# A change to a kernel

A Trainium2 kernel in raw Bass. Each change is traced through the code before it is run; then its result is given, and at the end why.

## The inputs

From the reference program:

~~~python
kernel_name = 'mk_adaln_d1_jaxref_r4_0b277d'
~~~

The reference program's inputs, by name, type and shape:

~~~text
L0_attn_x: float32 [2, 2048, 256]
L0_attn_W_q: float32 [256, 256]
L0_attn_b_q: float32 [256]
L0_attn_W_k: float32 [256, 256]
L0_attn_b_k: float32 [256]
L0_attn_W_v: float32 [256, 256]
L0_attn_b_v: float32 [256]
L0_attn_W_o: float32 [256, 256]
L0_attn_b_o: float32 [256]
L0_attn_W_s: float32 [256, 256]
L0_ffn_router_w: float32 [256, 8]
L0_ffn_router_b: float32 [8]
L0_ffn_w1: float32 [8, 256, 1024]
L0_ffn_b1: float32 [8, 1024]
L0_ffn_w2: float32 [8, 1024, 256]
L0_ffn_b2: float32 [8, 256]
L0_c: float32 [2, 256]
L0_wmod: float32 [256, 1536]
~~~

## The kernel

This version passes the check below. Parts that the changes do not touch are left out, as marked.

~~~python
from contextlib import ExitStack
import concourse.bass as bass
from concourse import mybir
F32 = mybir.dt.float32
BF16 = mybir.dt.bfloat16
F32R = mybir.dt.float32r
I32 = mybir.dt.int32
U32 = mybir.dt.uint32
ALU = mybir.AluOpType
ACT = mybir.ActivationFunctionType
AX = mybir.AxisListType
P = 128
NB = 2
T = 2048
D = 256
KD = D // P
H = 16
HD = D // H
G = NB * H
KT = T // P
NT = NB * KT
CH = 512
CT = CH // P
NCH = T // CH
EPS = 1e-5
SCALE = float(HD) ** -0.5
# ... lines 27 to 32 left out
SCORE_BANKS = 3
PIECES = 2
PAIRS_Q = (0, 0, 1)
PAIRS_K = (0, 1, 0)
KROWS = HD * len(PAIRS_Q)
MROWS = KROWS + PIECES
HALF = 64
NBUF = 3
PAD = 192
HALVES = 2
TH = T // HALVES
UNITS = G * HALVES
STEPS = UNITS * KT
STRIP = TH // 4
QT = TH // P
LEAD = 8
# ... lines 49 to 60 stand in the diff
PLAIN = 2
TAKEN = 2 * CAP
TOPBIT = 29
class Link:
    def __init__(self, engine, sem):
        self.engine, self.sem = engine, sem
        self.base, self.round, self.per, self.n = 0, 0, 0, 0
    def loop(self, reg, per):
        self.base += self.n
        self.round, self.per, self.n = reg, per, 0
    def end(self, rounds):
        assert self.n == self.per, (self.n, self.per)
        self.base += rounds * self.per
        self.round, self.per, self.n = 0, 0, 0
    def __call__(self, ins):
        ins.then_inc(self.sem, 1)
        self.n += 1
        self.engine.wait_ge(self.sem, self.base + self.round * self.per + self.n)
def adaln_moe_block(nc, x, w_q, b_q, w_k, b_k, w_v, b_v, w_o, b_o, w_s, router_w, router_b,
                    w1, b1, w2, b2, c, w_mod, out):
    ctx = ExitStack()
    with ctx:
# ... lines 83 to 87 left out
        q_parts = nc.dram_tensor("q_parts", (PIECES, D, NB * T + PAD), F32, kind="Internal").ap()
        k_parts = nc.dram_tensor("k_parts", (PIECES, D, NB * T + PAD), F32, kind="Internal").ap()
        m_dram = nc.dram_tensor("m_rows", (UNITS, PIECES, 2, CH), F32, kind="Internal").ap()
        r_dram = nc.dram_tensor("inverse_sums", (G // HG * HALVES, HG, TH), F32, kind="Internal").ap()
        o_dram = nc.dram_tensor("o_rows", (UNITS, P, STRIP), F32, kind="Internal").ap()
        h2_dram = nc.dram_tensor("h2_rows", (NB * T, D), F32, kind="Internal").ap()
        ps = ctx.enter_context(nc.psum_tensor("ps", [P, 8 * 512], F32))
        def bank(i, n=1):
            return ps[:, i * 512:(i + n) * 512]
# ... lines 97 to 114 left out
        ao = sb("ao", [P, NB * KD, T])
        qp = sb("qp", [P, NBUF, T // 2], F32R)
        kp = sb("kp", [P, NBUF, T], F32R)
        pt = sb("pt", [P, PTS, TH])
        v_st = sb("v_st", [P, NBUF, KT, 32])
        pmax = sb("pmax", [P, 2, 2 * KT])
# ... lines 121 to 123 left out
        o_sb = sb("o_sb", [P, 2, STRIP])
        sums_c = sb("sums_c", [P, HALVES, TH // HD])
        stage_a = sb("stage_a", [P, 2, CT * D])
        stage_b = sb("stage_b", [P, 2, CT * D])
        inv = stage_a[:].rearrange("p s (a t) -> p (s a t)", t=TH)
        wo_sb = stage_b[:, 0, 2 * D:4 * D].rearrange("p (k n) -> p k n", k=KD)
        bo_row = stage_b[:, 1, 2 * D:3 * D]
        x_all = ao[:, :, :].rearrange("p a b -> p (a b)").rearrange("p (t d) -> p t d", d=D)
        h_t = [pt[:, 2 * i, :].rearrange("p (k t) -> p k t", k=KD) for i in range(2)]
# ... lines 133 to 149 left out
        operands_in = [sem(f"operands_in{u}") for u in range(NBUF)]
# ... lines 151 to 153 left out
        def load_rows(sp, u, rows, cols, r):
            i, j = PAIRS_Q[r], PAIRS_K[r]
            for half in range(2):
                at = HALF * half + r * HD
                chunks_of_half = q_parts[i, rows, cols].rearrange("r (c f t) -> f r c t", f=2, t=CH)
                sp.dma_start(qp[at:at + HD, u, :].bitcast(F32).rearrange("r (c t) -> r c t", t=CH),
                             chunks_of_half[half]).then_inc(operands_in[u], 16)
                sp.dma_start(kp[at:at + HD, u, :].bitcast(F32), k_parts[j, rows, cols]).then_inc(operands_in[u], 16)
        def place_maxima(sp, u):
            h, f = divmod(u, HALVES)
# ... lines 164 to 168 left out
            for half in range(2):
                at = HALF * half + KROWS
                sp.dma_start(qp[at:at + PIECES, h % NBUF, f * CH:(f + 1) * CH].bitcast(F32),
# ... lines 172 to 180 left out
        def fill_group(pe, n, slot):
            u, k = divmod(n, KT)
            h, f = divmod(u, HALVES)
            r, a, c = h % NBUF, f * (QT // 2) + k // NCH, k % NCH
            for half in range(2):
                rows = slice(HALF * half, HALF * half + KROWS)
                last = nc.tensor.matmul(slot[:, half * CH:(half + 1) * CH], qp[rows, r, a * P:(a + 1) * P],
                                        kp[rows, r, c * CH:(c + 1) * CH], start=True, stop=True)
            last.then_inc(groups_full, 1)
        def reduce_group(dve, v, n, slot):
            u, k = divmod(n, KT)
# ... lines 192 to 194 left out
            if k == KT - 1:
# ... lines 196 to 206 left out
        xb = with_x.enter_context(nc.sbuf_tensor("xb", [P, NT, D], F32))
        side = xb[:].rearrange("p t d -> p (t d)")
        side_used = 0
        def on_side(rows, *shape):
# ... lines 211 to 214 left out
            at, side_used = side_used, side_used + n
            names = ["a", "b", "c"][:len(shape)]
            spread = " ".join(names)
            return side[0:rows, at:at + n].rearrange(f"p ({spread}) -> p {spread}", **dict(zip(names, shape)))
# ... lines 219 to 226 left out
        minus = on_side(2, CH)
        parts = [pt[:, i, :].rearrange("p (s t) -> p s t", s=PIECES) for i in (4, 5, 1, 3)]
# ... lines 229 to 242 left out
        PIECE_TILES = ((0, CT), (CT, 2 * CT), (2 * CT, KT), (KT, NT))
# ... lines 244 to 246 left out
        scores_full, scores_out = sem("scores_full"), sem("scores_out")
# ... lines 248 to 261 left out
        def project_sp(sp):
# ... lines 263 to 276 left out
            def store_unit(n, u):
                sp.wait_ge(low_done, n * 4 + (u + 1))
                dst, rows = (q_parts, k_parts)[u // 2], (u % 2) * P
                sp.dma_start(dst[:, rows:rows + P, n * CH:(n + 1) * CH].rearrange("s p t -> p s t"),
                             parts[u]).then_inc(stored[u], 16)
            def place_first_queries(n):
                half, c = n % 2, n // 2
                for r, i in enumerate(PAIRS_Q):
                    at = HALF * half + r * HD
                    sp.dma_start(qp[at:at + HD, 0, c * CH:(c + 1) * CH].bitcast(F32),
                                 parts[0][0:HD, i, :]).then_inc(stored[0], 16)
            def place_first_keys(n):
                for r, j in enumerate(PAIRS_K):
                    for half in range(2):
                        at = HALF * half + r * HD
                        sp.dma_start(kp[at:at + HD, 0, n * CH:(n + 1) * CH].bitcast(F32),
                                     parts[2][0:HD, j, :]).then_inc(stored[2], 16)
            sp.wait_ge(minus_set, 1)
            for u in range(NBUF):
                for half in range(2):
                    at = HALF * half + KROWS
                    sp.dma_start(kp[at:at + PIECES, u, :].bitcast(F32).rearrange("r (c t) -> r c t", t=CH),
                                 minus.unsqueeze(1).broadcast_to([PIECES, NCH, CH])).then_inc(minus_in, 16)
            for n in range(chunks):
                if n == chunks - 1:
                    place_maxima(sp, 0)
                for u in range(4):
# ... lines 304 to 308 left out
                    if n in (NCH, NCH + 1) and u > 0:
# ... lines 310 to 313 left out
                        load_rows(sp, head, slice(head * HD, (head + 1) * HD), slice(0, T), u - 1)
        def project_pool(pool):
            nc.gpsimd.iota(iota_i[:], pattern=[[1, P]], base=P, channel_multiplier=-1).then_inc(iota_done, 1)
            nc.gpsimd.memset(v_st[:, :, :, HD:32], 0.0).then_inc(link_pool_sem, 1)
            pool.wait_ge(link_pool_sem, 1)
            nc.gpsimd.memset(v_st[:, :, :, HD:HD + 1], 1.0).then_inc(link_pool_sem, 1)
# ... lines 320 to 324 left out
            for n in range(NCH, chunks):
                pool.wait_ge(transposed, n - 1)
                for t in range(CT):
                    at = n * CT + t
                    last = nc.gpsimd.tensor_scalar(stage_a[:, n % 2, t * D:(t + 1) * D], x_all[:, at, :],
                                                   mv[:, at, 0:1], rstd[:, at:at + 1], ALU.subtract, ALU.mult)
                last.then_inc(xn_ready_b, 1)
            split_maxima(pool, nc.gpsimd, 0)
        def project_act(act):
# ... lines 334 to 341 left out
            nc.scalar.activation(c_t[:, 1], c_t[:, 0], ACT.Exp, scale=-1.0).then_inc(exp_c, 1)
# ... lines 343 to 351 left out
            def modulate(n):
# ... lines 353 to 355 left out
                for k in range(KD):
                    nc.scalar.activation(h_t[n % 2][:, k, :], bank(k), ACT.Identity,
                                         bias=mod_col[:, 0, k, n // NCH:n // NCH + 1],
                                         scale=mod_col[:, 1, k, n // NCH:n // NCH + 1]).then_inc(ht_ready, 1)
# ... lines 360 to 366 left out
            for n in range(chunks):
# ... lines 368 to 373 left out
                if n < NB:
                    act.wait_ge(gates_full, n + 1)
                    nc.scalar.copy(mod_row[:, n].rearrange("p m d -> p (m d)"), bank(6, 2)).then_inc(gates_out, 1)
# ... lines 377 to 382 left out
                if n == NCH:
                    act.wait_ge(rstd_ready, 1)
                    nc.scalar.activation(nwt[:, 1, 0:1], nwt[:, 1, 0:1], ACT.Exp, scale=0.0)
        def project_dve(dve):
# ... lines 387 to 407 left out
            def normalise(n):
                if n > 1:
                    dve.wait_ge(transposed, n - 1)
                for t in range(CT):
                    at = n * CT + t
                    last = v.tensor_scalar(stage_a[:, n % 2, t * D:(t + 1) * D], x_all[:, at, :],
                                           mv[:, at, 0:1], rstd[:, at:at + 1], ALU.subtract, ALU.mult)
                last.then_inc(xn_ready, 1)
            def add_bias_v(n, half):
                dve.wait_ge(v_full, n * 2 + half + 1)
                at = n * CT + half * 2
                v.tensor_tensor(v_all[:, at:at + 2, :], v_bank(n, half).rearrange("p (t d) -> p t d", d=D),
# ... lines 420 to 443 left out
            cols = bank(3)[:, 0:2 * KD * NB].rearrange("p (m k b) -> p m k b", m=2, k=KD)
            v.tensor_copy(mod_col[:, 0], cols[:, 0])
            v.tensor_scalar_add(mod_col[:, 1], cols[:, 1], 1.0)
# ... lines 447 to 455 left out
            for n in range(chunks):
# ... lines 457 to 461 left out
                if n == 2:
                    dve.wait_ge(late_full, 1)
                    cols = bank(6)[:, P:P + 2 * KD * NB].rearrange("p (m k b) -> p m k b", m=2, k=KD)
                    v.tensor_copy(mod_col[:, 2], cols[:, 0])
                    v.tensor_scalar_add(mod_col[:, 3], cols[:, 1], 1.0)
                    v.tensor_copy(b1_col[:], bank(6)[:, 0:E * NF]).then_inc(late_out, 1)
                if n == 0:
                    dve.wait_ge(xc_in[2], 16)
                    measure(2 * CT, KT)
                    spread(2)
                    invert_root(2)
                if n == 1:
                    dve.wait_ge(xc_in[3], 16)
                    measure(KT, KT + KT // 2)
                if n == 2:
                    measure(KT + KT // 2, NT)
# ... lines 478 to 486 left out
        def scores(pe, s, half):
            u, kt = divmod(s, KT)
            h, f = divmod(u, HALVES)
            n = s * 2 + half
            if kt == 0 and half == 0:
                pe.wait_ge(maxima_in[u % 2], (u // 2 + 1) * 32)
            if n == 0:
                pe.wait_ge(minus_in, 16 * 2 * NBUF)
            if n == 2:
                pe.wait_ge(low_done, chunks * 4 - 1)
            if n >= SCORE_BANKS:
                pe.wait_ge(scores_out, n - SCORE_BANKS + 1)
            rows = slice(HALF * half, HALF * half + MROWS)
            nc.tensor.matmul(bank(n % SCORE_BANKS), kp[rows, h % NBUF, kt * P:(kt + 1) * P],
                             qp[rows, h % NBUF, f * CH:(f + 1) * CH], start=True, stop=True).then_inc(scores_full, 1)
        def project_pe(pe):
            mm = nc.tensor.matmul
# ... lines 504 to 515 left out
            def unit(n, u):
                at = n * 4 + u
                if at >= 4:
                    pe.wait_ge(low_done, at - 3 if n < NCH else at - 1)
                w = (wqs, wk_sb)[u // 2]
                for k in range(KD):
                    last = mm(unit_bank(n, u), w[:, k, (u % 2) * P:(u % 2 + 1) * P], h_t[n % 2][:, k, :],
                              start=k == 0, stop=k == KD - 1)
                last.then_inc(unit_full, 1)
            def values(n, half):
                at = n * 2 + half
# ... lines 527 to 530 left out
                if at >= 2:
                    pe.wait_ge(v_out, at - 1)
                for t in range(2):
                    for k in range(KD):
                        tok = (half * 2 + t) * P
                        last = mm(v_bank(n, half)[:, t * D:(t + 1) * D], h_t[n % 2][:, k, tok:tok + P],
                                  wv_sb[:, k, :], start=k == 0, stop=k == KD - 1)
                last.then_inc(v_full, 1)
            def gates(b):
# ... lines 540 to 542 left out
                for half in range(2):
                    for k in range(KD):
                        last = mm(bank(6 + half), silu_b[:, k, b, :],
# ... lines 546 to 548 left out
            def columns(m, which, dst):
                for mt in range(KD):
                    for k in range(KD):
                        at = which * D + mt * P
                        last = mm(dst[:, (m * KD + mt) * NB:(m * KD + mt + 1) * NB], wmod_sb[:, k, at:at + P],
# ... lines 554 to 574 left out
            for mt in range(KD):
                for m in range(KD):
                    mm(bank(2)[:, mt:mt + 1], ws_sb[:, m, mt * P:(mt + 1) * P], bq_col[:, m:m + 1],
# ... lines 578 to 583 left out
            for i in range(KD):
                for m in range(KD):
                    last = mm(bank(5)[:, i * D:(i + 1) * D], wqt[:, m, i * P:(i + 1) * P], ws_sb[:, m, :],
# ... lines 587 to 591 left out
            for n in range(chunks):
# ... lines 593 to 603 left out
                    nc.tensor.transpose(bank(6)[:, 0:E * NF], b1_rows[:],
                                        ident[0:E * NF, 0:E * NF]).then_inc(late_full, 1)
                if n + 1 < chunks:
                    turn_chunk(n + 1)
                group_after(n, "t")
                for half in range(2):
                    if n == chunks - 1:
                        scores(pe, 0, half)
                    values(n, half)
                    group_after(n, f"v{half}")
        xb_in, xb_ready = [sem(f"xb_in{b}") for b in range(NB)], sem("xb_ready")
        with nc.Block() as block:
            pv_done, acc_out, v_staged = sem("pv_done"), sem("acc_out"), sem("v_staged")
            o_stored = [sem(f"o_stored{i}") for i in range(2)]
            o_in = [sem(f"o_in{f}") for f in range(HALVES)]
            sums_in = [sem(f"sums_in{f}") for f in range(HALVES)]
            inverse_made, inverse_saved = sem("inverse_made"), sem("inverse_saved")
# ... lines 621 to 633 stand in the diff
                return v.reciprocal(sums_c[:, f, :], sums_c[:, f, :])
            def load_inverse(sp, k, f):
                at = k * HALVES + f
                sp.wait_ge(inverse_made, at + 1)
                sp.dma_start(r_dram[at].rearrange("h (q c) -> (h q) c", q=HD), sums_c[:, f, :]).then_inc(inverse_saved, 16)
                sp.wait_ge(inverse_saved, at * 16 + 16)
                for h in range(HG):
                    sp.dma_start(inv[h * HD:(h + 1) * HD, f * TH:(f + 1) * TH],
                                 r_dram[at, h].partition_broadcast(HD)).then_inc(inverse_in[f], 16)
            def normalise(g, k, f):
                part = ao[:, k, f * TH:(f + 1) * TH]
                return g.tensor_tensor(part, part, inv[:, f * TH:(f + 1) * TH], ALU.mult)
            @block.sync
            def _(sp):
                project_sp(sp)
                def load_next(g):
                    sp.wait_ge(scores_full, (g + 1) * HALVES * KT * 2)
                    if g == 0:
                        for w in range(4):
                            sp.wait_ge(stored[w], stored_by(w, chunks))
                    h = g + NBUF
                    for r in range(len(PAIRS_Q)):
                        load_rows(sp, h % NBUF, slice((h % H) * HD, (h % H + 1) * HD), slice((h // H) * T, (h // H + 1) * T), r)
                def store_output(u):
                    sp.wait_ge(acc_out, u + 1)
                    sp.dma_start(o_dram[u], o_sb[:, u % 2, :]).then_inc(o_stored[u % 2], 16)
# ... lines 660 to 679 stand in the diff
                        sp.wait_ge(normalised, (h // HG - 1) * HALVES + f + 1)
                    load_inverse(sp, h // HG, f)
                for u in range(UNITS):
                    if u > 0:
                        store_output(u - 1)
                    if u + 1 < UNITS:
                        place_maxima(sp, u + 1)
                    if u > 0:
                        load_output(u - 1)
                    if u == 2:
                        sp.wait_ge(v_out, chunks * 2)
                        sp.wait_ge(low_done, chunks * 4)
                    if u in (2, 4):
                        b = u // 2 - 1
                        sp.dma_start(xb[:, b * KT:(b + 1) * KT, :],
                                     x[b].rearrange("(t p) d -> p t d", p=P)).then_inc(xb_in[b], 16)
                    if u > 1 and (u - 2) // HALVES % HG == HG - 1:
                        finish_group(u - 2)
                    if u % HALVES and u // HALVES + NBUF < G:
                        load_next(u // HALVES)
                finish_group(UNITS - 2)
                store_output(UNITS - 1)
                load_output(UNITS - 1)
            @block.gpsimd
            def _(pool):
                project_pool(pool)
                def stage_v(h, r):
# ... lines 707 to 717 stand in the diff
                pool.wait_ge(late_in, 16 * 6)
                pool.wait_ge(gates_out, NB)
                for h in range(NBUF):
                    stage_v(h, h)
                link = links["pool"] = Link(pool, link_pool_sem)
                link.base = 3
                sign, size = (stage_b[:, j, 0:NB * D].rearrange("p (b d) -> p b d", b=NB) for j in range(2))
                for m in (0, 3):
                    gates = mod_row[:, :, m, :]
                    link(g.tensor_scalar(sign, gates, 0.0, 2.0, ALU.is_ge, ALU.mult))
                    link(g.tensor_scalar(sign, sign, -1.0, None, ALU.add))
                    link(g.tensor_tensor(size, gates, sign, ALU.mult))
                    link(g.tensor_scalar(size, size, 0.25, None, ALU.max))
                    link(g.tensor_tensor(gates, size, sign, ALU.mult))
                link(g.tensor_scalar(mod_row[:, :, 2, :], mod_row[:, :, 2, :], 1.0, None, ALU.add))
# ... lines 733 to 736 left out
                link.base, link.n = link.base + link.n, 0
                for u in range(1, UNITS):
                    split_maxima(pool, g, u)
                    if 6 <= u < 6 + 2 * NB:
                        b, half = (u - 6) // 2, KT // 2
                        t = (u - 6) * half
                        pool.wait_ge(xb_in[b], 16)
                        g.tensor_tensor(xb[:, t:t + half, :], xb[:, t:t + half, :],
                                        gbo[:, b:b + 1, :].broadcast_to([P, half, D]), ALU.add).then_inc(xb_ready, 1)
                    if u % HALVES == 0 and u // HALVES - 1 + NBUF < G:
                        restage_v(u // HALVES - 1 + NBUF)
                    done, f = divmod(u - 3, HALVES)
                    if u > 2 and done % HG == HG - 1:
                        normalise_part(done // HG, f)
            @block.scalar
# ... lines 752 to 775 stand in the diff
                project_dve(dve)
# ... lines 777 to 783 stand in the diff
                    done = u - 3
                    if k == AHEAD % KT and done >= 0 and done // HALVES % HG == HG - 1:
                        invert(done)
                    reduce_group(dve, v, n, group_slot(n))
                invert(UNITS - 2)
            @block.tensor
            def _(pe):
                project_pe(pe)
                mm = nc.tensor.matmul
                def next_group(n):
                    u, k = divmod(n, KT)
                    h, f = divmod(u, HALVES)
                    r = h % NBUF
                    if f == 0 and k == 0:
                        pe.wait_ge(operands_in[r], (h // NBUF + (r > 0)) * 16 * loads_of_head)
                    if n == EARLY_GROUPS:
                        pe.wait_ge(low_done, chunks * 4)
# ... lines 801 to 847 stand in the diff
        h2_c = pt[:, 0:4:2, :].rearrange("p s (t d) -> p s t d", d=D)
        w_slots = v_all[:].rearrange("p t d -> p (t d)").rearrange("p (s n) -> p s n", s=2)
        w1_sb = [w_slots[:, s, 0:KD * FF].rearrange("p (k f) -> p k f", k=KD) for s in range(2)]
        w2_sb = [w_slots[:, s, KD * FF:].rearrange("p (f d) -> p f d", f=NF) for s in range(2)]
        w1_v = w1.rearrange("e (k p) f -> e p k f", p=P)
        w2_v = w2.rearrange("e (f p) d -> e p f d", p=P)
        w1_h = [kp[:, s, :].rearrange("p (k f) -> p k f", k=KD) for s in range(2)]
        weights_in = [sem(f"weights_in{s}") for s in range(2)]
        w1_high, w1_low = sem("w1_high"), sem("w1_low")
        def take_w1_high(act, e):
            act.wait_ge(weights_in[e % 2], e // 2 * 32 + 32)
            nc.scalar.copy(w1_h[e % 2], w1_sb[e % 2]).then_inc(w1_high, 1)
        out_stored = sem("out_stored")
        h2_stored = [sem(f"h2_stored{p}") for p in range(2)]
        h2_ready, xn2_ready, rows_turned = (sem(n) for n in ("h2_ready", "xn2_ready", "rows_turned"))
        y_full, y_out = sem("y_full"), sem("y_out")
        h2_turned, h2t_ready, l_full, l_out = sem("h2_turned"), sem("h2t_ready"), sem("l_full"), sem("l_out")
        var2_done, root2_done = sem("var2_done"), sem("root2_done")
        b_of = lambda n: slice(n // NCH, n // NCH + 1)
        with nc.Block() as block:
            @block.sync
            def _(sp):
                for par in range(2):
                    sp.sem_inc(h2_stored[par], 16)
                for e in range(2):
                    sp.dma_start(w1_sb[e], w1_v[e]).then_inc(weights_in[e], 16)
                    sp.dma_start(w2_sb[e], w2_v[e]).then_inc(weights_in[e], 16)
                for n in range(chunks):
                    if n == 2:
                        sp.wait_ge(normalised, G // HG * HALVES - 2)
                        load_inverse(sp, G // HG - 1, 1)
                    rows = slice(n * CT, (n + 1) * CT)
                    sp.wait_ge(y_out, n * 2 + 4)
                    sp.dma_start(out_rows[:, rows, :], xb[:, rows, :]).then_inc(out_stored, 16)
                    sp.wait_ge(h2_ready, n * 2 + 2)
                    sp.dma_start(h2_rows[:, rows, :], h2_c[:, n % 2]).then_inc(h2_stored[n % 2], 16)
                sp.wait_ge(out_stored, 16 * chunks)
                for par in range(2):
                    sp.wait_ge(h2_stored[par], 16 * pairs + 16)
# ... lines 887 to 893 stand in the diff
            def _(act):
                def take_h2(n, par):
                    act.wait_ge(h2_turned, n + 3)
                    act.wait_ge(l_full, n + 1)
                    for k in range(KD):
                        nc.scalar.activation(h2_t[:, par, k, :], bank(4 + k), ACT.Identity,
                                             bias=mod_col[:, 2, k, b_of(n)], scale=mod_col[:, 3, k, b_of(n)]).then_inc(h2t_ready, 1)
                def take_rows(n, par):
                    act.wait_ge(rows_turned, n + 1)
                    act.wait_ge(h2_stored[par], n // 2 * 16 + 16)
                    for half in range(2):
                        nc.scalar.copy(h2_c[:, par, 2 * half:2 * half + 2, :],
                                       bank(half).rearrange("p (t d) -> p t d", d=D)).then_inc(h2_ready, 1)
                def root(n, par):
                    act.wait_ge(var2_done, n + 1)
                    nc.scalar.activation(nwt[:, 1, par * CT:(par + 1) * CT], nwt[:, 0, par * CT:(par + 1) * CT],
# ... lines 910 to 920 left out
            @block.vector
            def _(dve):
# ... lines 923 to 925 left out
                def body(n, par, logits_of):
                    for half in range(2):
                        dve.wait_ge(y_full, n * 2 + (half + 5))
                        rows = xb[:, bass.ds(n * CT + half * 2, 2), :]
                        v.tensor_tensor(rows, bank(2 + half).rearrange("p (t d) -> p t d", d=D), rows,
# ... lines 931 to 939 left out
                    link(last)
                    var, root, tmp = (nwt[:, j, par * CT:(par + 1) * CT] for j in range(3))
                    v.tensor_scalar_add(var, mv[:, par * CT:(par + 1) * CT, 1], EPS).then_inc(var2_done, 1)
                    dve.wait_ge(root2_done, n + 1)
                    newton(v, link, rstd2[:, par, :], var, root, tmp)
                    dve.wait_ge(h2_turned, n + 1)
                    for t in range(CT):
                        last = v.tensor_scalar(xn2[:, par, t, :], xb[:, bass.ds(n * CT + t, 1), :].squeeze(1), mv[:, par * CT + t, 0:1],
                                               rstd2[:, par, t:t + 1], ALU.subtract, ALU.mult)
                    last.then_inc(xn2_ready, 1)
                def take_logits(n, par):
                    dve.wait_ge(l_full, n + 3)
                    v.tensor_tensor(logits[:, bass.ds(n * CT, CT), :],
                                    bank(6 + par)[:, 0:CT * E].rearrange("p (t e) -> p t e", e=E),
                                    rb_row[:].unsqueeze(1).broadcast_to([P, CT, E]), ALU.add).then_inc(l_out, 1)
# ... lines 955 to 961 stand in the diff
                take_logits(chunks - 1, 1)
            @block.tensor
            def _(pe):
                mm = nc.tensor.matmul
                pe.sem_inc(y_full, 4)
                pe.sem_inc(h2_turned, 2)
                pe.sem_inc(l_full, 2)
                def turn(src, b0, done):
                    for k in range(KD):
                        for t in range(CT):
                            last = nc.tensor.transpose(bank(b0 + k)[:, t * P:(t + 1) * P], src[:, t, k * P:(k + 1) * P], ident[:])
                    last.then_inc(done, 1)
                def turn_h2(n, par):
                    pe.wait_ge(xn2_ready, n + 1)
                    pe.wait_ge(h2t_ready, n * 2 + 2)
                    turn(xn2[:, par], 4, h2_turned)
                def project(n):
                    if n >= NCH and n % 2 == 0:
                        pe.wait_ge(normalised, (G // HG - 1) * HALVES + (n - NCH) // 2 + 1)
                    for half in range(2):
                        pe.wait_ge(y_out, n * 2 + half + 1)
                        for t in range(2):
                            at = (n % NCH) * CH + (half * 2 + t) * P
                            for k in range(KD):
                                last = mm(bank(2 + half)[:, t * D:(t + 1) * D], ao[:, n // NCH * KD + k, at:at + P],
                                          wog[:, n // NCH, k, :], start=k == 0, stop=k == KD - 1)
                        last.then_inc(y_full, 1)
                def route(n, par):
                    pe.wait_ge(h2t_ready, n * 2 + 4)
                    pe.wait_ge(l_out, n + 1)
                    for t in range(CT):
                        for k in range(KD):
                            last = mm(bank(6 + par)[:, t * E:(t + 1) * E], h2_t[:, par, k, t * P:(t + 1) * P],
# ... lines 995 to 1016 left out
        with ExitStack() as s2:
# ... lines 1018 to 1068 left out
            with nc.Block() as block:
                @block.gpsimd
# ... lines 1071 to 1100 left out
                @block.scalar
                def _(act):
                    act.wait_ge(exps_in, 1)
                    nc.scalar.activation(logits[:], logits[:], ACT.Exp).then_inc(exps_done, 1)
                @block.vector
                def _(dve):
# ... lines 1107 to 1139 left out
                    link.end(TOPBIT // BITS)
# ... lines 1141 to 1173 left out
                @block.tensor
                def _(pe):
                    mm = nc.tensor.matmul
# ... lines 1177 to 1181 left out
                    with pe.Fori(0, (TOPBIT + 1) // (BITS + 1)) as i:
                        for j in range(BITS + 1):
                            pe.wait_ge(counted, i * (BITS + 1) + (j + 1))
                            mm(bank(1)[:, 0:1], same[:], count[:], start=True, stop=True).then_inc(totalled, 1)
                    for j in range((TOPBIT + 1) // (BITS + 1) * (BITS + 1), TOPBIT + 1):
                        pe.wait_ge(counted, j + 1)
                        mm(bank(1)[:, 0:1], same[:], count[:], start=True, stop=True).then_inc(totalled, 1)
                    pe.wait_ge(masks_done, 1)
                    for m in range(2):
                        for i in range(2):
                            at = (m * 2 + i) * P
                            last = nc.tensor.transpose(bank(2).bitcast(BF16)[:, at:at + P], masks2[:, m, i * P:(i + 1) * P], ident_bf[:])
                    last.then_inc(masks_turned, 1)
                    flat = lambda a: a.rearrange("p e t -> p (e t)")
                    for j, mask in enumerate((masks[:, 1], sel[:])):
                        pe.wait_ge(prefix_in, j + 1)
                        if j == 0:
                            pe.wait_ge(consts, 1)
                            mm(bank(3)[:, 0:E], ones_bf[:], n_gt[:], start=True, stop=True)
                        mm(bank(4 + j)[:, 0:E * NT], ones_bf[:], flat(ahead[:]), start=True, stop=False)
                        mm(bank(4 + j)[:, 0:E * NT], below[:], flat(mask), start=False, stop=True).then_inc(prefix_out, 1)
            gather_at = sb2("gather_at", [P, 2, CC], U32)
            scatter_at = sb2("scatter_at", [P, 2, CC], U32)
            gb_tok = pt[:, 4, :].rearrange("p (c d) -> p c d", c=CC)
            contrib = pt[:, 5, :].rearrange("p (c d) -> p c d", c=CC)
# ... lines 1207 to 1209 left out
            tok_f = [pt[:, e, :].rearrange("p (k t) -> p k t", k=KD) for e in range(PLAIN)]
            hid = ao[:].rearrange("p a b -> p (a b)")[:, 0:NF * CAP].rearrange("p (f t) -> p f t", f=NF)
# ... lines 1212 to 1221 left out
            with nc.Block() as block:
                @block.sync
# ... lines 1224 to 1230 left out
                @block.gpsimd
# ... lines 1232 to 1258 left out
                @block.scalar
                def _(act):
                    act.sem_inc(hid_out, 2)
                    def take_tokens_high(e, par):
                        act.wait_ge(tok_turned, e + 1)
                        for k in range(KD):
                            nc.scalar.copy(tok_h[:, par, k, :], bank(k)).then_inc(tok_high, 1)
                    def take_list(n):
                        act.wait_ge(listed, n * 4 + 6)
                        nc.scalar.copy(list_t[:], bank(6)[:, 0:P]).then_inc(list_out, 1)
# ... lines 1269 to 1282 left out
                @block.vector
# ... lines 1284 to 1347 left out
                @block.tensor
                def _(pe):
                    mm = nc.tensor.matmul
# ... lines 1351 to 1358 left out
                    def sum_list(n, g8):
# ... lines 1360 to 1362 left out
                        for t in range(8):
                            tile = g8 * 8 + t
                            strip = 32 * (t % 4)
                            last = mm(bank(6)[strip:strip + 32, 0:P], placed[:, tile, :], one_hot[:, g8 % 2, t, :],
                                      start=tile < 4, stop=tile >= NT - 4)
                        last.then_inc(listed, 1)
                    def make_list(n):
                        pe.wait_ge(list_out, n + 1)
                        mm(bank(6)[:, 2 * P:2 * P + 2 * CC], list_t[:], weights[:].rearrange("r v c -> r (v c)"),
# ... lines 1372 to 1377 left out
                    def body(e, i, par, more):
# ... lines 1379 to 1385 left out
                        for f in range(NF):
                            pe.wait_ge(hid_out, e * NF + (f + 1))
                            for i, (w, t, k) in enumerate(products):
                                last = mm(bank(2 + f % 2), w[:, k, f * P:(f + 1) * P], t[:, k, :],
# ... lines 1390 to 1398 left out
                        for cc in range(CC):
                            pe.wait_ge(eo_out, e * CC + (CC, 2, 3, CC + 1)[cc])
                            for f in range(NF):
                                last = mm(bank(eo_banks[cc])[:, 0:D], hid[:, f, cc * P:(cc + 1) * P], w2_sb[par][:, f, :],
# ... lines 1403 to 1422 left out
~~~

## The check

Each version is built for the chip and then run in the instruction-level simulator with its race detector on. The run must end, and the outputs must be finite and agree with the reference within bounds. A version can fail by a data race, a semaphore race, a deadlock, NaN or inf, wrong values, a read of memory that it has not written, or a refusal by the build. The simulator fills memory that was never written with NaN and refuses most reads of bytes that still belong to an earlier tile. The race detector takes semaphore waits and drains, with what follows from them, as order. Queue order serves between TensorE's matmuls and transposes, except in the row-tile case below; on another engine it does not order a compute instruction's write after an earlier compute instruction's read, whatever the distance. It also counts as data races, when nothing orders them, two engines on one PSUM bank and 32-partition quadrant, reads included; two matmuls from different row tiles of one tiling mode into one bank and quadrant; and two Pool instructions in which different Q7 cores both read or both write the same 16 partitions, the cores being counted from each operand's start partition. A wait on an engine's compute instruction covers its earlier compute instructions. Most reads of SBUF or PSUM bytes last written under another tensor's name are refused, padding included.

## Change 1, to the kernel above

~~~diff
--- before.py
+++ after.py
@@ -49,12 +49,7 @@
 AHEAD = KT + LEAD
 EARLY = 3
 EARLY_GROUPS = 25
-BLOCK = 3
-DELAY = 2
-UNIT_CHUNKS = 2 * KT
-BLOCKS = -(-UNIT_CHUNKS // BLOCK)
-FIRST_BLOCK = UNIT_CHUNKS - (BLOCKS - 1) * BLOCK
-QB = CH // 4
+LAG = 3
 PTS = 6
 HG = D // HD // KD
 BITS = 7
@@ -621,13 +616,6 @@
             inverse_in = [sem(f"inverse_in{f}") for f in range(HALVES)]
             normalised = sem("normalised")
             acc = bank(7)[:, 0:STRIP]
-            def blocks_until(n):
-                u, c = divmod(n, UNIT_CHUNKS)
-                return u * BLOCKS + (c - FIRST_BLOCK) // BLOCK + 2
-            def chunks_of(block):
-                u, b = divmod(block, BLOCKS)
-                end = u * UNIT_CHUNKS + FIRST_BLOCK + b * BLOCK
-                return range(end - (BLOCK if b else FIRST_BLOCK), end)
             def group_slot(n):
                 return bank(5 - 2 * (n % 2), 2)
             def inverse(v, f):
@@ -660,20 +648,17 @@
                 def load_output(u):
                     g, f = divmod(u, HALVES)
                     rows = slice((g % HG) * HD, (g % HG + 1) * HD)
+                    cols = slice(f * TH, (f + 1) * TH)
                     strips = o_dram[u].rearrange("(j r) c -> r j c", r=32)
                     sp.wait_ge(o_stored[u % 2], (u // 2 + 1) * 16)
-                    for half in range(2):
-                        part = ao[rows, g // HG, f * TH + half * CH:f * TH + (half + 1) * CH]
-                        sp.dma_start(part.rearrange("r (j c) -> r j c", c=QB),
-                                     strips[0:HD, :, half * QB:(half + 1) * QB]).then_inc(o_in[f], 16)
+                    sp.dma_start(ao[rows, g // HG, cols].rearrange("r (j c) -> r j c", c=STRIP),
+                                 strips[0:HD]).then_inc(o_in[f], 16)
                     if g >= HG:
                         sp.wait_ge(inverse_saved, ((g // HG - 1) * HALVES + f + 1) * 16)
                     for j in range(4):
-                        for half in range(2):
-                            at = (g % HG) * HD + half * (HD // 2) + 2 * j
-                            sp.dma_start(sums_c[at:at + 2, f, :],
-                                         strips[HD, j, half * QB:(half + 1) * QB].rearrange("(q c) -> q c", q=2)
-                                         ).then_inc(sums_in[f], 16)
+                        at = (g % HG) * HD + 4 * j
+                        sp.dma_start(sums_c[at:at + 4, f, :],
+                                     strips[HD, j].rearrange("(q c) -> q c", q=4)).then_inc(sums_in[f], 16)
                 def finish_group(u):
                     h, f = divmod(u, HALVES)
                     if h >= HG:
@@ -707,11 +692,11 @@
                     nc.gpsimd.tensor_copy(v_st[:, r, :, 0:HD],
                                           v_all[:, (h // H) * KT:(h // H + 1) * KT, (h % H) * HD:(h % H + 1) * HD]).then_inc(v_staged, 1)
                 def restage_v(h):
-                    pool.wait_ge(pv_done, (h - NBUF + 1) * HALVES * BLOCKS)
+                    pool.wait_ge(pv_done, (h - NBUF + 1) * HALVES * KT)
                     stage_v(h, h % NBUF)
                 g = nc.gpsimd
                 def normalise_part(k, f):
-                    pool.wait_ge(o_in[f], (k + 1) * HG * 32)
+                    pool.wait_ge(o_in[f], (k + 1) * HG * 16)
                     pool.wait_ge(inverse_in[f], (k + 1) * HG * 16)
                     normalise(g, k, f).then_inc(normalised, 1)
                 pool.wait_ge(v_out, NCH * 2)
@@ -752,24 +737,25 @@
             def _(act):
                 project_act(act)
                 def take_output(u):
-                    act.wait_ge(pv_done, (u + 1) * BLOCKS)
+                    act.wait_ge(pv_done, (u + 1) * KT)
                     if u > 1:
                         act.wait_ge(o_stored[u % 2], (u // 2) * 16)
                     nc.scalar.copy(o_sb[:, u % 2, :], acc).then_inc(acc_out, 1)
-                for n in range(STEPS * 2):
-                    if n % UNIT_CHUNKS == BLOCK and n > UNIT_CHUNKS:
-                        take_output(n // UNIT_CHUNKS - 1)
-                    s, half = divmod(n, 2)
-                    if half == 0 and s in (0, 2):
+                for s in range(STEPS):
+                    if s % KT == LAG - 1 and s > KT:
+                        take_output(s // KT - 1)
+                    if s in (0, 2):
                         act.wait_ge(v_full, chunks * 2 - 2 + s)
-                    if half == 0 and s in (1, 3, 4, 5):
+                    if s in (1, 3, 4, 5):
                         w = (2, 3, 0, 1)[(1, 3, 4, 5).index(s)]
                         act.wait_ge(stored[w], stored_by(w, chunks))
                     if s >= PTS:
-                        act.wait_ge(pv_done, blocks_until(n - 2 * PTS))
-                    act.wait_ge(scores_full, n + 1)
-                    nc.scalar.activation(pt[:, s % PTS, half * CH:(half + 1) * CH], bank(n % SCORE_BANKS),
-                                         ACT.Exp, scale=SCALE).then_inc(scores_out, 1)
+                        act.wait_ge(pv_done, s - PTS + 1)
+                    for half in range(2):
+                        n = s * 2 + half
+                        act.wait_ge(scores_full, n + 1)
+                        nc.scalar.activation(pt[:, s % PTS, half * CH:(half + 1) * CH], bank(n % SCORE_BANKS),
+                                             ACT.Exp, scale=SCALE).then_inc(scores_out, 1)
                 take_output(UNITS - 1)
             @block.vector
             def _(dve):
@@ -777,7 +763,7 @@
                 v = nc.vector
                 def invert(u):
                     h, f = divmod(u, HALVES)
-                    dve.wait_ge(sums_in[f], (h + 1) * 128)
+                    dve.wait_ge(sums_in[f], (h + 1) * 64)
                     inverse(v, f).then_inc(inverse_made, 1)
                 for n in range(EARLY_GROUPS, STEPS):
                     u, k = divmod(n, KT)
@@ -801,47 +787,40 @@
                         pe.wait_ge(v_out, chunks * 2 - 1)
                     pe.wait_ge(groups_out, n - 1)
                     fill_group(pe, n, group_slot(n))
-                def weigh(block):
-                    u, b = divmod(block, BLOCKS)
+                def weigh(s):
+                    u, kt = divmod(s, KT)
                     h = u // HALVES
-                    if b == 0:
+                    if kt == 0:
                         pe.wait_ge(v_staged, h + 1)
                         pe.wait_ge(v_out, chunks * 2)
                         if u > 0:
                             pe.wait_ge(acc_out, u)
-                    ready = chunks_of(block)
-                    pe.wait_ge(scores_out, ready[-1] + 1)
-                    for s in sorted({n // 2 for n in ready}):
-                        kt = s % KT
-                        halves = [n % 2 for n in ready if n // 2 == s]
-                        first, many = halves[0], len(halves)
-                        probs = pt[:, s % PTS, first * CH:(first + many) * CH].rearrange("p (h t) -> p h t", h=many)
-                        for j in range(4):
-                            last = mm(acc[32 * j:32 * (j + 1), first * QB:(first + many) * QB], v_st[:, h % NBUF, kt, :],
-                                      probs[:, :, j * QB:(j + 1) * QB], start=kt == 0, stop=kt == KT - 1)
+                    pe.wait_ge(scores_out, (s + 1) * 2)
+                    for j in range(4):
+                        last = mm(acc[32 * j:32 * (j + 1), :], v_st[:, h % NBUF, kt, :],
+                                  pt[:, s % PTS, j * STRIP:(j + 1) * STRIP], start=kt == 0, stop=kt == KT - 1)
                     last.then_inc(pv_done, 1)
                 next_group(EARLY_GROUPS)
                 for s in range(1, EARLY):
                     for half in range(2):
                         scores(pe, s, half)
-                blocks = UNITS * BLOCKS
-                group, chunk = EARLY_GROUPS + 1, 2 * EARLY
-                for block in range(DELAY, blocks):
-                    weigh(block - DELAY)
-                    b = block % BLOCKS
-                    many = FIRST_BLOCK if b == DELAY else BLOCK
-                    twice = b != DELAY and (b == 0 or b > DELAY and b % 2 == 1) or block == 2 * DELAY
-                    for n in range(many):
-                        if n == (0 if twice or b == DELAY else 1) and group < STEPS:
-                            next_group(group)
-                            group += 1
-                        scores(pe, *divmod(chunk, 2))
-                        chunk += 1
-                    if twice and group < STEPS:
+                group = EARLY_GROUPS + 1
+                for s in range(EARLY, STEPS):
+                    first = (s - LAG) % KT == 0 and s > EARLY
+                    if not first:
+                        weigh(s - LAG)
+                    scores(pe, s, 0)
+                    if group < STEPS:
                         next_group(group)
                         group += 1
-                for block in range(blocks - DELAY, blocks):
-                    weigh(block)
+                    scores(pe, s, 1)
+                    if first:
+                        weigh(s - LAG)
+                    if group < AHEAD + s + 1 and s % 2 == 0 and group < STEPS:
+                        next_group(group)
+                        group += 1
+                for s in range(STEPS - LAG, STEPS):
+                    weigh(s)
         h2_t = pt[:, 1:4:2, :].rearrange("p s (k t) -> p s k t", k=KD)
         ao_c = stage_a[:].rearrange("p s (t d) -> p s t d", d=D)
         xn2 = stage_b[:].rearrange("p s (t d) -> p s t d", d=D)
@@ -887,7 +866,7 @@
             @block.gpsimd
             def _(pool):
                 for f in range(HALVES):
-                    pool.wait_ge(o_in[f], G * 32)
+                    pool.wait_ge(o_in[f], G * 16)
                     pool.wait_ge(inverse_in[f], G * 16)
                     normalise(nc.gpsimd, G // HG - 1, f).then_inc(normalised, 1)
             @block.scalar
@@ -955,7 +934,7 @@
                 dve.wait_ge(xb_ready, 2 * NB)
                 for n in range(chunks):
                     if n == 2:
-                        dve.wait_ge(sums_in[1], G * 128)
+                        dve.wait_ge(sums_in[1], G * 64)
                         inverse(v, 1).then_inc(inverse_made, 1)
                     body(n, n % 2, lambda: take_logits(n - 2, n % 2) if n > 1 else None)
                 take_logits(chunks - 2, 0)
~~~

### Trace

1. Hunks in order.
- Constants: `BLOCK`, `DELAY`, `UNIT_CHUNKS`, `BLOCKS`, `FIRST_BLOCK` and `QB` go; `LAG = 3` comes.
- `blocks_until` and `chunks_of` go.
- `load_output`: one `o_in` DMA per unit instead of two, four `sums_in` DMAs instead of eight, new column layout.
- Pool: the `pv_done` count in `restage_v` and the `o_in` count in `normalise_part`.
- ACT: `take_output` counts, and a loop over steps with the pt wait `s - PTS + 1`.
- DVE `invert`: 64 per head.
- PE: `weigh(s)` per step into bank 7, and a new interleave.
- Second block: `G * 16` on `o_in`, `G * 64` on `sums_in`.

2. Removed names. H=16, HD=16, G=32, UNITS=64, KT=16, STEPS=1024, TH=1024, CH=512, STRIP=256. Every printed use of the removed names is rewritten. Left-out lines might use one; they cannot be judged.

3. Output layout. `acc[32 * j:32 * (j + 1), :]` takes moving columns `j * STRIP:(j + 1) * STRIP`, so strip j column c is time 256j+c. The load writes `"r (j c) -> r j c", c=STRIP`, shape [16,4,256], from `strips[0:HD]`, also [16,4,256]. Both give time 256j+c. The shapes match, and the SBUF side steps partitions only in dim 0.

4. Sums layout. Row 16 of each strip comes from the ones column of `v_st`. `sums_c` holds 64 columns per partition, and partition h*16+q is time 64q+c. The code writes strip j as [4,64] at `(g % HG) * HD + 4 * j`, so q=4j+q' and time is 256j+64q'+c. This is what `r_dram` expects through `"h (q c) -> (h q) c", q=HD`. For j=3, partitions 12 to 15 of the head are filled, so all 16 are covered.

5. Counts. One `o_in` DMA per (head, f) gives 16 per head: pool waits (k+1)*8*16, final G*16. Four sums DMAs give 64 per head: (h+1)*64, final G*64. `pv_done` rises once per step: a unit is 16, a head is 32, and `restage_v` waits (h-2)*32, which is exactly heads 0 to h-3. `take_output` waits (u+1)*16. All agree.

6. Accumulation in bank 7. At kt=0 each of four matmuls has `start=True` and covers the 256 columns of its own quadrant. The Trainium skill's PSUM page says the clear acts on bank and written quadrants, so strips do not disturb one another. Later kt values accumulate. M=32, K=128, N=256 fits one bank, and strips differ only in column tile.

7. Does ACT write pt too early or PE read it too early? `weigh(s)` waits `scores_out` (s+1)*2, which covers both halves, and ACT writes in that order. ACT at s≥6 waits `pv_done` s-5, so `weigh(s-6)`, the last reader of slot s%6, has completed. At s=6 it waits for 1, the reader of slot 0. For the first six slots, the `v_full` and `stored[w]` waits survive, now before the halves: s=0,2 for `h_t`, s=1,3,4,5 for `parts` slots 1,3,4,5. These match.

8. PE and ACT in the first trips. PE issues steps 1 and 2 of scores, then at s=3 `first` is false because `s > EARLY` fails. `weigh(0)` waits `v_staged` 1, all `v_out` and `scores_out` 2; ACT gives 2 from step 0. The earlier `next_group(25)` keeps its own waits. Scores 6 waits `scores_out` 4, which is given by step 1. Score 7 waits 5, from step 2 first half. No cycle arises.

9. Unit boundary, u=1. ACT at s=18 (18%16=2) calls `take_output(0)` and waits `pv_done` 16, i.e. `weigh(15)`. PE issues that at s=18 before scores(18,0), needing `scores_out` 32, which ACT gave after step 15. At s=19 `first` holds: scores 38 waits 36 and 39 waits 37. ACT gives 37 after taking the output and doing half 0 of step 18. Then `weigh(16)` waits `acc_out` 1. Thus bank 7 is not rewritten while ACT reads it, and neither engine waits in a circle. ACT's later pt waits, such as s=22 needing 17, come after `weigh(16)` is issued.

10. Group cadence. Group 26 comes first at s=3. At s=4, 27 is filled, then `28 < 29` admits 28. At s=5, 29. At s=6, 30, then `31 < 31` fails. From there step s fills s+24. The last, 1023, comes at s=999. Unit u's final group 16u+15 is filled at s=16u-9, before scores of unit u. For unit 1, group 31 comes at s=7, ahead of s=16. Each fill waits `groups_out` n-1, so the two slots (banks 3,4 and 5,6) stay protected. The halves use row tiles at 0 and 64 but separate banks, and score banks are reused only after `scores_out`.

11. Can DVE, SP and Pool close a cycle with this cadence? DVE calls `invert(done)` before group 16(done+3)+8, filled at s=16(done+2). It needs `load_output(done)`, in SP iteration done+1. That iteration first needs `acc_out` done+1 (about s=16(done+1)+2) and `place_maxima(done+2)`, whose groups end at s=16(done+1)+7. Both precede the invert. For done=14: SP iteration 15 loads, and iteration 16 finishes after `invert(14)` at n=280. Pool iteration 17 then normalises and `split_maxima` 18 follows, in time for s=288. `load_next(0)` waits `scores_full` 64, at s=31; head 3's first group is at s=72. At the end, `load_output(62)` precedes the DVE tail's `invert(62)`. No cycle. Left-out waits inside `split_maxima` and `reduce_group` are not judged.

12. Could a later DMA satisfy the smaller `o_in` threshold? Head 8, f=0 is unit 16, loaded in SP iteration 17 after `place_maxima(18)`. Pool's split 18 follows its iteration-17 normalisation, which waited 128. So the wait is passed before the new increment is issued. For `sums_in`, head 8's DMA waits `inverse_saved` 16, which follows `inverse_made` and the DVE wait. The WAR on `sums_c` closes on the same line.

13. Other reuse. `o_sb[u%2]` is guarded by `o_stored` (u//2)*16; store u follows `acc_out`. `v_st` reuse waits for all 32 weighs of head h-3. `qp`/`kp` reloading waits for all scores of head g, and its groups ended earlier, at s=32g+7; matmuls complete in order. `ao` over `x_all` follows `acc_out` 1, itself behind all of `v_out`.

14. Weighing: layouts, counts and waits close. The riskiest access is the restarted write of bank 7 by `weigh(16u)` after scores of step 16u+3, closed by `pe.wait_ge(acc_out, u)`. What remains uncertain is left-out code only. The forecast is a pass.

Verdict before the run: it passes the check (chance of passing: 92 in 100).

### Result

The version passed the check. It also gave the right result on a Trainium2 chip.

## Why change 1 passed

A near version failed with a data race:

~~~text
PsumBankConflict: PSUM bank conflict (core 0): Activation READ(ps) and the earlier PE WRITE(ps) both use PSUM bank 7, partitions 0-31, and nothing orders them: the earlier instruction is PE instruction #438 and engine Activation is only synchronized with PE instructions through #437.
Prior Instruction I-12340 :  PE Matmult wait:S[scores_out]>=34 out=[dt.float32@ps_set+3840:[[4096, 32], [1, 256]]] in=[dt.float32@pt_set+4096:[[6144, 128], [512, 2], [1, 128]], dt.float32@v_st_set:[[1536, 128], [1, 32]]] start_tensor_calc=True stop_tensor_calc=False tile_size=(128, 32) tile_position=(0, 0) 
[cut]
~~~

From that version to this one (the hunks that bear on the fault; 6 others are left out):

~~~diff
--- before.py
+++ after.py
@@ -621,13 +616,5 @@
             inverse_in = [sem(f"inverse_in{f}") for f in range(HALVES)]
             normalised = sem("normalised")
-            def acc(u):
-                return bank(7)[:, u % 2 * STRIP:(u % 2 + 1) * STRIP]
-            def blocks_until(n):
-                u, c = divmod(n, UNIT_CHUNKS)
-                return u * BLOCKS + (c - FIRST_BLOCK) // BLOCK + 2
-            def chunks_of(block):
-                u, b = divmod(block, BLOCKS)
-                end = u * UNIT_CHUNKS + FIRST_BLOCK + b * BLOCK
-                return range(end - (BLOCK if b else FIRST_BLOCK), end)
+            acc = bank(7)[:, 0:STRIP]
             def group_slot(n):
                 return bank(5 - 2 * (n % 2), 2)
@@ -754,22 +738,23 @@
                 project_act(act)
                 def take_output(u):
-                    act.wait_ge(pv_done, (u + 1) * BLOCKS)
+                    act.wait_ge(pv_done, (u + 1) * KT)
                     if u > 1:
                         act.wait_ge(o_stored[u % 2], (u // 2) * 16)
-                    nc.scalar.copy(o_sb[:, u % 2, :], acc(u)).then_inc(acc_out, 1)
-                for n in range(STEPS * 2):
-                    if n % UNIT_CHUNKS == 2 * BLOCK and n > UNIT_CHUNKS:
-                        take_output(n // UNIT_CHUNKS - 1)
-                    s, half = divmod(n, 2)
-                    if half == 0 and s in (0, 2):
+                    nc.scalar.copy(o_sb[:, u % 2, :], acc).then_inc(acc_out, 1)
+                for s in range(STEPS):
+                    if s % KT == LAG - 1 and s > KT:
+                        take_output(s // KT - 1)
+                    if s in (0, 2):
                         act.wait_ge(v_full, chunks * 2 - 2 + s)
-                    if half == 0 and s in (1, 3, 4, 5):
+                    if s in (1, 3, 4, 5):
                         w = (2, 3, 0, 1)[(1, 3, 4, 5).index(s)]
                         act.wait_ge(stored[w], stored_by(w, chunks))
                     if s >= PTS:
-                        act.wait_ge(pv_done, blocks_until(n - 2 * PTS))
-                    act.wait_ge(scores_full, n + 1)
-                    nc.scalar.activation(pt[:, s % PTS, half * CH:(half + 1) * CH], bank(n % SCORE_BANKS),
-                                         ACT.Exp, scale=SCALE).then_inc(scores_out, 1)
+                        act.wait_ge(pv_done, s - PTS + 1)
+                    for half in range(2):
+                        n = s * 2 + half
+                        act.wait_ge(scores_full, n + 1)
+                        nc.scalar.activation(pt[:, s % PTS, half * CH:(half + 1) * CH], bank(n % SCORE_BANKS),
+                                             ACT.Exp, scale=SCALE).then_inc(scores_out, 1)
                 take_output(UNITS - 1)
             @block.vector
@@ -803,22 +788,16 @@
                     pe.wait_ge(groups_out, n - 1)
                     fill_group(pe, n, group_slot(n))
-                def weigh(block):
-                    u, b = divmod(block, BLOCKS)
+                def weigh(s):
+                    u, kt = divmod(s, KT)
                     h = u // HALVES
-                    if b == 0:
+                    if kt == 0:
                         pe.wait_ge(v_staged, h + 1)
                         pe.wait_ge(v_out, chunks * 2)
-                        if u > 1:
-                            pe.wait_ge(acc_out, u - 1)
-                    ready = chunks_of(block)
-                    pe.wait_ge(scores_out, ready[-1] + 1)
-                    for s in sorted({n // 2 for n in ready}):
-                        kt = s % KT
-                        halves = [n % 2 for n in ready if n // 2 == s]
-                        first, many = halves[0], len(halves)
-                        probs = pt[:, s % PTS, first * CH:(first + many) * CH].rearrange("p (h t) -> p h t", h=many)
-                        for j in range(4):
-                            last = mm(acc(u)[32 * j:32 * (j + 1), first * QB:(first + many) * QB], v_st[:, h % NBUF, kt, :],
-                                      probs[:, :, j * QB:(j + 1) * QB], start=kt == 0, stop=kt == KT - 1)
+                        if u > 0:
+                            pe.wait_ge(acc_out, u)
+                    pe.wait_ge(scores_out, (s + 1) * 2)
+                    for j in range(4):
+                        last = mm(acc[32 * j:32 * (j + 1), :], v_st[:, h % NBUF, kt, :],
+                                  pt[:, s % PTS, j * STRIP:(j + 1) * STRIP], start=kt == 0, stop=kt == KT - 1)
                     last.then_inc(pv_done, 1)
                 next_group(EARLY_GROUPS)
@@ -826,22 +805,21 @@
                     for half in range(2):
                         scores(pe, s, half)
-                blocks = UNITS * BLOCKS
-                group, chunk = EARLY_GROUPS + 1, 2 * EARLY
-                for block in range(DELAY, blocks):
-                    weigh(block - DELAY)
-                    b = block % BLOCKS
-                    many = FIRST_BLOCK if b == DELAY else BLOCK
-                    twice = b != DELAY and (b == 0 or b > DELAY and b % 2 == 1) or block == 2 * DELAY
-                    for n in range(many):
-                        if n == (0 if twice or b == DELAY else 1) and group < STEPS:
-                            next_group(group)
-                            group += 1
-                        scores(pe, *divmod(chunk, 2))
-                        chunk += 1
-                    if twice and group < STEPS:
+                group = EARLY_GROUPS + 1
+                for s in range(EARLY, STEPS):
+                    first = (s - LAG) % KT == 0 and s > EARLY
+                    if not first:
+                        weigh(s - LAG)
+                    scores(pe, s, 0)
+                    if group < STEPS:
                         next_group(group)
                         group += 1
-                for block in range(blocks - DELAY, blocks):
-                    weigh(block)
+                    scores(pe, s, 1)
+                    if first:
+                        weigh(s - LAG)
+                    if group < AHEAD + s + 1 and s % 2 == 0 and group < STEPS:
+                        next_group(group)
+                        group += 1
+                for s in range(STEPS - LAG, STEPS):
+                    weigh(s)
         h2_t = pt[:, 1:4:2, :].rearrange("p s (k t) -> p s k t", k=KD)
         ao_c = stage_a[:].rearrange("p s (t d) -> p s t d", d=D)
~~~

The easiest place to break is bank 7 at a unit boundary, where ACT's `take_output` copies it while PE is ready to begin the next unit. In this version `weigh(s)` with `kt == 0` and `u > 0` executes `pe.wait_ge(acc_out, u)` before its first matmul. `acc_out` reaches u only when the copy of unit u-1 has completed. In the other direction `act.wait_ge(pv_done, (u + 1) * KT)` holds the copy until the unit's last matmul.

The near version split the bank into `bank(7)[:, u % 2 * STRIP:(u % 2 + 1) * STRIP]` and waited only under `if u > 1`, for `acc_out` u-1. Unit 1 therefore started with no wait on the copy of unit 0. Its message names a PE write at `ps_set+3840` = 7*512 + 256, the unit 1 half, behind `S[scores_out]>=34`, its first block (chunks 32 and 33). The reader is likely `take_output(0)`. The columns are disjoint, but the bank and partitions 0-31 are shared. The rule, in the message and on the Trainium skill's PSUM page, counts bank and quadrant, not address. That page measures such overlap on trn2 as an error with wrong reads; the near version on a chip is not run.

The new wait closes no circle in the LAG loop: ACT reaches `take_output(0)` with scores up to 35 and then needs `weigh(15)`, and PE issues all of these before `weigh(16)`. `weigh(16)` is issued after scores 38 and 39, which need `scores_out` 36 and 37. ACT reaches 37 only after `take_output(0)`, so PE already waits past the copy at score 39.

The trace in hindsight. The forecast was right. Step 9 decided it: `weigh(16)` waits `acc_out` 1 and ACT's copy waits `pv_done` 16, issued at s=18, so there is neither a race nor a circle. Step 14 named the same access and line. Recounted and sound: group 26 at s=3, group 1023 at s=999, invert at n=280, `sums_in` 64 per head, `o_in` 128 for eight heads. Steps 2 and 11 left unprinted lines open, and step 12 needs the unprinted wait in `place_maxima` for its order; the pass settles these for the simulator, and the chip's right result supports it for the runs made there.

To carry over. When an accumulator's PSUM halves alternate or its restart moves, check that the next unit's first matmul waits for the other engine's copy from the same bank and quadrant, even where the columns are disjoint, and that this wait is issued after the scores the copying engine needs first.
